# A change to a kernel

A Trainium2 kernel in raw Bass. Each change is traced through the code before it is run; then its result is given, and at the end why.

## The inputs

The reference program's inputs, by name, type and shape:

~~~text
x: float32 [8, 512, 1024]
ctx_2048: float32 [8, 512, 1024]
g_xattn: float32 [1]
g_ffn: float32 [1]
L0_xattn_ssm_kernel: float32 [64, 1024]
L0_xattn_D: float32 [64]
L0_ffn_G: float32 [1024, 8]
L0_ffn_gate_w: float32 [8, 128, 1024]
L0_ffn_up_w: float32 [8, 128, 1024]
L0_ffn_down_w: float32 [8, 1024, 128]
L0_ffn_lora_A: float32 [8, 16, 1024]
L0_ffn_lora_B: float32 [8, 1024, 16]
~~~

## The kernel

This version passes the check below. Parts that the changes do not touch are left out, as marked.

~~~python
from contextlib import ExitStack
import concourse.bass as bass
from concourse import mybir
F32 = mybir.dt.float32
F32R = mybir.dt.float32r
ALU = mybir.AluOpType
ACT = mybir.ActivationFunctionType
AX = mybir.AxisListType
P = 128
B, CH, L = 8, 512, 1024
HD = 8
NH = CH // HD
HT = 2
CT = HT * HD
NT = CH // CT
NC = L // P
IB = HD * B
WR = IB + IB // 2
ND = 4
YC = ND * IB + IB // 2
# ... lines 21 to 30 left out
HALF = 512
E, F, R = 8, 128, 16
# ... lines 33 to 35 left out
WQ = E * WC // NT
BQ = R * L // P * E // NT
WT = WQ + BQ
TOKENS = NT * P
GT = 4
LANDED = 32 * NT // E
SLOTS = 2 * TOKENS // P + E - 1
SG = SLOTS + 1
# ... lines 44 to 55 stand in the diff
    eng.wait_ge(routed.split, done + 1)
    V.tensor_scalar(routed.row_i[:, :, part], routed.block_i[:, :, part], P - 1, None, ALU.bitwise_and).then_inc(routed.split, 1)
    eng.wait_ge(routed.split, done + 2)
    V.tensor_scalar(routed.block_i[:, :, part], routed.block_i[:, :, part], P.bit_length() - 1, None,
                    ALU.logical_shift_right).then_inc(routed.split, 1)
# ... lines 61 to 72 stand in the diff
    def __init__(self, nc, ctx, g_xattn, g_ffn, ident, order, utri, ones, iota, grid, number):
        sb = lambda n, s: ctx.enter_context(nc.sbuf_tensor("const_" + n, s, F32))
        self.g_xattn, self.g_ffn = sb("g_xattn", [P, 1]), sb("g_ffn", [P, 1])
        self.ident, self.utri, self.ones = sb("ident", [P, P]), sb("utri", [P, P]), sb("ones", [P, P])
        self.order = sb("order", [P, E])
        self.iota = sb("iota", [P, P])
        self.grid = sb("grid", [P, SG])
        self.number = sb("number", [P, NT + 1])
        self.first = [(self.ident, ident), (self.g_xattn, g_xattn), (self.g_ffn, g_ffn)]
        self.later = [(self.order, order), (self.utri, utri), (self.ones, ones), (self.iota, iota),
                      (self.grid, grid), (self.number, number)]
class Chosen:
    def __init__(self, nc, ctx):
        sb = lambda n, s, dt=F32: ctx.enter_context(nc.sbuf_tensor(n, s, dt))
# ... lines 87 to 95 left out
class Weights:
    def __init__(self, nc, ctx):
        sb = lambda n, s, dt=F32: ctx.enter_context(nc.sbuf_tensor(n, s, dt))
        self.lb = ctx.enter_context(nc.sbuf_tensor("lora_b", [P, 2, L], F32R))
# ... lines 100 to 104 left out
        sb = lambda n, s, dt=F32: ctx.enter_context(nc.sbuf_tensor(n, s, dt))
# ... lines 106 to 108 left out
        part = bass.AP(tensor=w_d.tensor, offset=w_d.offset + NT // E * e * P * WT + WQ,
                       ap=[[WT, P], [P * WT, NT // E], [1, BQ]])
# ... lines 111 to 115 left out
    def load(self, eng, whi_d, wlo_d, e, singly=False):
# ... lines 117 to 129 left out
        eng.indirect_dma_start(out=self.buffer[k % NB][:], out_offset=None, in_=normed_d,
                               in_offset=bass.IndirectOffsetOnAxis(ap=keep.token[:, k:k + 1], axis=0)) \
            .then_inc(self.landed[k % NB], 16)
class Routed:
    def __init__(self, nc, ctx):
        sb = lambda n, s, dt=F32: ctx.enter_context(nc.sbuf_tensor(n, s, dt))
        I32 = mybir.dt.int32
        self.early, self.late = slice(0, TE), slice(TE, NT)
        self.rows_hi = [sb(f"kvhi{h}", [P, NC, YC], F32R) for h in range(HT)]
        self.rows_lo = [sb(f"kvlo{h}", [P, NC, YC], F32R) for h in range(HT)]
        self.scores, self.weight = sb("scores", [P, NT, E]), sb("weight", [P, NT, 2 * E])
        self.one_hot = sb("one_hot", [P, 2, NT, E])
        self.chosen, self.sums = sb("chosen", [P, NT, E], F32R), sb("sums", [P, E], F32R)
        self.place = sb("place", [P, 2, NT])
        self.row_i, self.block_i = sb("row_i", [P, 2, NT], I32), sb("block_i", [P, 2, NT], I32)
        self.row, self.block = sb("row_f", [P, 2, NT]), sb("block_f", [P, 2, NT])
        self.both = sb("utri_ones", [P, 2 * P], F32R)
        self.utri, self.ones = self.both[:, 0:P], self.both[:, P:2 * P]
        self.before = sb("before", [P, E, E])
# ... lines 149 to 163 stand in the diff
        sb = lambda n, s, dt=F32: ctx.enter_context(nc.sbuf_tensor(n, s, dt))
        sem = lambda n: ctx.enter_context(nc.semaphore(n))
        x_nat = [sb(f"x_nat{p}", [P, L]) for p in range(2)]
        x_new = [sb(f"x_new{p}", [P, L]) for p in range(2)]
        xn = sb("xn", [P, L])
        cT = [sb(f"cT{p}", [P, HT, NC, WR]) for p in range(2)]
        qT = [sb(f"qT{p}", [P, HT, NC, WR]) for p in range(2)]
# ... lines 171 to 182 left out
        ident, gate = constants.ident, constants.g_xattn
# ... lines 184 to 195 left out
        dcol = sb("dcol", [NH, 1])
        gt = sb("gt", [P, 1])
        epsc = sb("epsc", [P, 1])
# ... lines 199 to 210 left out
        Y = [ctx.enter_context(nc.psum_tensor(f"Y{s}", [P, 2, HALF], F32)) for s in range(2)]
        OP = ctx.enter_context(nc.psum_tensor("OP", [P, L], F32))
# ... lines 213 to 223 stand in the diff
        k_sum = sem("k_sum")
        khi_done, klo_done = sem("khi_done"), sem("klo_done")
# ... lines 226 to 238 left out
        shared_ready, common_done = sem("shared_ready"), sem("common_done")
        joined = sem("joined")
        y_ready = sem("y_ready")
        z_done = sem("z_done")
# ... lines 243 to 262 left out
        xt_ready = sem("xt_ready")
        q_done = sem("q_done")
        es = sem("early_step")
        early_exp, early_counted = sem("early_exp"), sem("early_counted")
        sums_ready = sem("sums_ready")
# ... lines 268 to 274 stand in the diff
        stored = [lambda i: 8 * i, lambda i: 8 * i - 8]
        with nc.Block() as block:
            @block.sync
            def _(eng):
                eng.dma_start(krow, k_d).then_inc(k_in, 16)
                eng.dma_start(dcol[:], dskip_d).then_inc(k_in, 16)
# ... lines 281 to 305 left out
                def body(i, p, first=False, last=False):
                    if not first and not last:
                        eng.wait_ge(kv_done, 4 * i)
                        eng.dma_start(cT[1 - p][:], c_d[i + 1]).then_inc(c_in[1 - p], 16)
                    if not first:
                        eng.wait_ge(res_done, i)
                    if not last:
                        eng.dma_start(x_nat[1 - p][:], x_d[i + 1]).then_inc(x_in[1 - p], 16)
                    if not first:
                        eng.dma_start(out_d[i - 1], x_new[1 - p][:]).then_inc(x_out[1 - p], 16)
                    if not last:
                        eng.wait_ge(y_ready, 8 * i + 4)
                        windows(2 * i + 2, 0)
                    if not first:
                        eng.wait_ge(n2_done, i)
                        eng.dma_start(normed_d[i - 1, :, 0:L], n2[1 - p][:]).then_inc(n2_out[1 - p], 16)
                    eng.wait_ge(wlo_done, i + 1)
                    if not last:
                        eng.dma_start(w_raw[:], w_d[i + 1]).then_inc(w_in, 16)
                    eng.dma_start(whi_d[i], w_hi[:].bitcast(F32)).then_inc(w_out, 16)
                    eng.dma_start(wlo_d[i], w_lo[:].bitcast(F32)).then_inc(w_out, 16)
                    if not last:
                        eng.wait_ge(y_ready, 8 * i + 8)
                        windows(2 * i + 3, 1)
# ... lines 330 to 351 left out
            def _(eng):
# ... lines 353 to 380 left out
                def low_difference(n, h):
                    eng.wait_ge(diffhi_done, n + 1)
                    nc.gpsimd.tensor_tensor(diff_lo[h][:], diff[:], diff_hi[h][:].bitcast(F32),
                                            ALU.subtract).then_inc(difflo_done[h], 1)
                def low_w(i):
                    eng.wait_ge(whi_done, i + 1)
                    nc.gpsimd.tensor_tensor(w_lo[:], w_raw[:], w_hi[:].bitcast(F32), ALU.subtract).then_inc(wlo_done, 1)
# ... lines 388 to 395 left out
                def route_early():
# ... lines 397 to 411 stand in the diff
                    if not last:
                        head(i + 1, 1 - p, 0, 16 * (k + 1 + p))
                body(0, 0, 0)
# ... lines 415 to 422 left out
            def _(eng):
                def squares(n, p, h):
# ... lines 425 to 505 left out
                def take_small(i):
# ... lines 507 to 511 left out
                    nc.scalar.copy(gated[0:2 * E, :], XP[0:2 * E, 0:2 * P]).then_inc(small_done, 1)
                eng.wait_ge(k_sum, 1)
                nc.scalar.copy(krow_hi, krow).then_inc(khi_done, 1)
                eng.wait_ge(ks_sum, 1)
                nc.scalar.copy(ksum_hi, ksum).then_inc(kshi_done, 1)
                eng.wait_ge(const_in, 64)
                nc.scalar.activation(gt[:], gate[:], ACT.Tanh).then_inc(gate_ready, 1)
                nc.scalar.activation(routed.gate[:], constants.g_ffn[:], ACT.Tanh).then_inc(routed.gate_done, 1)
                nc.scalar.copy(ag_parts[:, :, 0, :], ag[:]).then_inc(ag_split, 1)
                root(0, 0, 16)
# ... lines 522 to 529 stand in the diff
                    high_w(i)
                    if not first:
                        normalize2(i - 1, 1 - p)
                    if not (isinstance(i, int) and i < 2):
                        take_small(i - 2)
                    if not last:
# ... lines 536 to 543 stand in the diff
                        high_n2(i - 1)
# ... lines 545 to 560 stand in the diff
                high_n2(NT - 1)
# ... lines 562 to 568 stand in the diff
                def multiply(i, p, h, n):
                    s, r = n % 2, ORDER[n]
                    idx = 8 * i + 4 * h + n
                    eng.wait_ge(y_ready, idx + 1)
# ... lines 573 to 577 left out
                    if n in (1, 2):
                        eng.wait_ge(common_done, 2 * i + h + 1)
                        nc.vector.tensor_tensor(y, y, common[h][:], (ALU.add, ALU.subtract)[n - 1]).then_inc(joined, 1)
# ... lines 581 to 620 left out
                def take_lr(i):
                    eng.wait_ge(turned, i + 1)
                    at = slice(i, i + 1) if isinstance(i, int) else bass.ds(i, 1)
                    to = logits[:, at, :].rearrange("p o n -> p (o n)")
                    nc.vector.tensor_reduce(to, view(XP[:], [[1, E], [P, 2], [E, 2]], HALF), AX.XY, ALU.add).then_inc(lr_done, 1)
# ... lines 626 to 642 left out
                nc.vector.tensor_tensor(ag_parts[:, :, 1, :], ag[:], ag_parts[:, :, 0, :].bitcast(F32), ALU.subtract).then_inc(ag_split, 1)
                n = [0]
                V = nc.vector
                def link(ins, name=None):
                    n[0] += 1
                    step_at[name] = n[0]
                    ins.then_inc(es, 1)
                    eng.wait_ge(es, n[0])
# ... lines 651 to 689 stand in the diff
                        residual(i - 1, 1 - p)
                    multiply(i, p, 0, 1)
                    total(i, p, 0, 1)
                    if not first:
                        invert2(i - 1)
                    multiply(i, p, 0, 2)
                    total(i, p, 0, 2)
                    multiply(i, p, 0, 3)
                    total(i, p, 0, 3)
                    if not (isinstance(i, int) and i < 2):
                        take_lr(i - 2)
                    if not last:
# ... lines 702 to 737 stand in the diff
                    w = slice(d * P, (d + 1) * P)
# ... lines 739 to 741 left out
                def shared(i, h):
# ... lines 743 to 748 left out
                    for a in range(2):
                        for c in range(2):
                            mm = block(OP[:, a * HALF:a * HALF + YC], t_hi[h], t_lo[h], 4 + a - c, diff_hi[h], diff_lo[h], c,
# ... lines 752 to 775 left out
                def transpose_x(i):
# ... lines 777 to 781 left out
                    for c in range(NC):
                        mm = nc.tensor.transpose(XP[:, c * P:(c + 1) * P], xn[:, c * P:(c + 1) * P], ident[:])
                    mm.then_inc(xt_ready, 1)
                def transpose_o(i, p):
                    eng.wait_ge(sum_done, 8 * i + 8)
                    eng.wait_ge(common_done, min(2 * i + 3, 2 * NT) if isinstance(i, int) else 2 * i + 3)
                    for c in range(NC):
                        mm = nc.tensor.transpose(OP[:, c * P:(c + 1) * P], oT[p][:, c, :], ident[:])
                    mm.then_inc(o_ready, 1)
                def transpose_n2(i, p):
# ... lines 792 to 796 left out
                    for c in range(NC):
                        mm = nc.tensor.transpose(XP[:, c * P:(c + 1) * P], n2[p][:, c * P:(c + 1) * P], ident[:])
                    mm.then_inc(n2t_ready, 1)
                def project(i):
                    eng.wait_ge(n2lo_done, i + 1)
                    eng.wait_ge(q_done, min(i + 3, NT) if isinstance(i, int) else i + 3)
                    for c in range(NC):
                        mm = nc.tensor.matmul(XP[0:2 * E, 0:2 * P], ag_parts[:, c].rearrange("p o n -> p (o n)"),
                                              n2_parts[:, c].rearrange("p o n -> p (o n)"), start=c == 0, stop=c == NC - 1)
                    mm.then_inc(ag_ready, 1)
                def turn(i):
                    eng.wait_ge(small_done, i + 1)
                    for half in range(2):
                        mm = nc.tensor.transpose(XP[:, HALF + half * P:HALF + (half + 1) * P],
                                                 gated[:, half * P:(half + 1) * P], ident[:])
# ... lines 812 to 819 stand in the diff
                    conv(i, 0, 1)
                    conv(i, 0, 2)
                    if not (isinstance(i, int) and i < 2):
                        project(i - 2)
                    conv(i, 0, 3)
                    shared(i, 1)
                    if not (isinstance(i, int) and i < 2):
                        turn(i - 2)
                    conv(i, 1, 0)
                    if not first:
                        transpose_n2(i - 1, 1 - p)
                    conv(i, 1, 1)
                    conv(i, 1, 2)
                    if not last:
                        transpose_x(i + 1)
                    conv(i, 1, 3)
# ... lines 836 to 867 stand in the diff
def route_tokens(nc, ctx, keep, routed, weights, rows, logits, constants, normed_d, whi_d, wlo_d, bhi_d, blo_d, weight_d, spare_d):
    sb = lambda n, s, dt=F32: ctx.enter_context(nc.sbuf_tensor(n, s, dt))
    sem = lambda n: ctx.enter_context(nc.semaphore(n))
    ps = lambda n, s: ctx.enter_context(nc.psum_tensor(n, s, F32))
    I32 = mybir.dt.int32
    order, iota, grid, number = constants.order, constants.iota, constants.grid, constants.number
    early, late = routed.early, routed.late
    sc, one_hot = routed.scores[:, late], routed.one_hot
    ta, tb = sb("ta", [P, TL, E]), sb("tb", [P, TL, E])
    chosen = sb("late_chosen", [P, TL, E], F32R)
    col, top = sb("col", [P, TL]), [sb(f"top{c}", [P, TL]) for c in range(2)]
    nt, end = sb("nt", [P, E]), sb("end", [P, E])
    begin = sb("begin", [P, E])
# ... lines 881 to 890 stand in the diff
    need_i = sb("need_i", [P, NB, SG], I32)
    CNT, IDX = ps("CNT", [P, HALF]), ps("IDX", [P, HALF])
    UNUSED = ps("UNUSED", [P, HALF])
    TOT = CNT[:, TL * E:(TL + 1) * E]
    weighted = sem("late_weighted")
# ... lines 896 to 900 left out
    token_done = sem("token_done")
# ... lines 902 to 911 stand in the diff
        def link(ins, name=None):
            n[0] += 1
            at[name] = n[0]
            ins.then_inc(rt, 1)
            eng.wait_ge(rt, n[0])
        def tokens(c):
# ... lines 918 to 923 stand in the diff
        eng.wait_ge(ex_done, 1)
        link(V.tensor_reduce(col[:], sc, AX.X, ALU.add))
        link(V.reciprocal(col[:], col[:]))
        link(V.tensor_tensor(sc, sc, tokens(col[:]), ALU.mult))
        for c, left in enumerate((sc, ta[:])):
            oh = one_hot[:, c, late]
# ... lines 930 to 937 left out
        link(V.tensor_tensor(chosen[:], one_hot[:, 0, late], one_hot[:, 1, late], ALU.add), "chosen")
# ... lines 939 to 942 left out
        link(V.tensor_scalar(nti[:], TOT, float(P - 1), float(P), ALU.add, ALU.max))
        link(V.tensor_scalar(nti[:], nti[:], P.bit_length() - 1, None, ALU.logical_shift_right))
        link(V.tensor_copy(nt[:], nti[:]))
# ... lines 946 to 965 stand in the diff
        link(V.tensor_reduce(expert[:], ended[:], AX.X, ALU.add))
# ... lines 967 to 973 left out
        V.tensor_scalar(keep.token[:], IDX[:, 0:SG], -1.0, 0.0, ALU.add, ALU.max).then_inc(token_done, 1)
        link(V.tensor_scalar(spare[:], IDX[:, 0:SG], 0.0, number[:, NT:NT + 1], ALU.is_equal, ALU.mult))
        V.scalar_tensor_tensor(out=keep.dest[:], in0=IDX[:, 0:SG], scalar=-1.0, in1=spare[:], op0=ALU.add,
                               op1=ALU.add)
# ... lines 978 to 986 left out
    def route_sync(eng):
# ... lines 988 to 990 left out
        eng.wait_ge(weighted, 1)
        eng.dma_start(weight_d[:, late], routed.weight[:, late]).then_inc(routed.weight_out, 16)
# ... lines 993 to 999 left out
        eng.wait_ge(keep.tables_done, 1)
# ... lines 1001 to 1027 stand in the diff
        eng.wait_ge(token_done, 1)
        for k in range(NB):
            rows.gather(eng, keep, normed_d, k)
            if k == 1:
                nc.gpsimd.memset(issued[:], 0.0).then_inc(first_rows, 1)
    def route_tensor(eng):
        def idle(count):
# ... lines 1035 to 1063 stand in the diff
    sem = lambda n: ctx.enter_context(nc.semaphore(n))
    ps = lambda n, s: ctx.enter_context(nc.psum_tensor(n, s, F32))
    ident = constants.ident
# ... lines 1067 to 1075 left out
    XT = ps("XU", [P, L])
    GU = [ps(f"GU{p}", [P, HALF]) for p in range(2)]
    D = [ps(f"DD{c}", [P, HALF]) for c in range(2)]
    xt_ready, xhi_done, xlo_done = sem("xt_ready3"), sem("xhi_done3"), sem("xlo_done3")
# ... lines 1080 to 1124 left out
        def slot(k, q, first=False, last=False):
# ... lines 1126 to 1146 left out
        slot(0, 0, first=True)
# ... lines 1148 to 1176 left out
        def slot(k, q, first=False, last=False):
# ... lines 1178 to 1193 left out
        slot(0, 0, first=True)
# ... lines 1195 to 1256 left out
        def slot(k, q, first=False, last=False):
# ... lines 1258 to 1273 left out
        slot(0, 0, first=True)
# ... lines 1275 to 1291 left out
        logits = ctx.enter_context(nc.sbuf_tensor("logits", [P, NT, E], F32))
        constants = Constants(nc, ctx, g1, g2, ident, order, utri, ones, iota, grid, number)
        routed, weights = Routed(nc, ctx), Weights(nc, ctx)
        by_token = normed.rearrange("t p l -> (t p) l")
        weight = by_token.rearrange("(t p) l -> p t l", p=P)[:, :, L:RW]
# ... lines 1297 to 1300 left out
        keep, rows = Chosen(nc, ctx), Rows(nc, ctx)
# ... lines 1302 to 1360 left out
    ins = [nc.dram_tensor("in_" + n, v.shape, mybir.dt.from_np(v.dtype), kind="ExternalInput").ap() for n, v in arrays.items()]
# ... lines 1362 to 1366 left out
~~~

## The check

Each version is built for the chip and then run in the instruction-level simulator with its race detector on. The run must end, and the outputs must be finite and agree with the reference within bounds. A version can fail by a data race, a semaphore race, a deadlock, NaN or inf, wrong values, a read of memory that it has not written, or a refusal by the build. The simulator fills memory that was never written with NaN and refuses most reads of bytes that still belong to an earlier tile. The race detector takes semaphore waits and drains, with what follows from them, as order. Queue order serves between TensorE's matmuls and transposes, except in the row-tile case below; on another engine it does not order a compute instruction's write after an earlier compute instruction's read, whatever the distance. It also counts as data races, when nothing orders them, two engines on one PSUM bank and 32-partition quadrant, reads included; two matmuls from different row tiles of one tiling mode into one bank and quadrant; and two Pool instructions in which different Q7 cores both read or both write the same 16 partitions, the cores being counted from each operand's start partition. A wait on an engine's compute instruction covers its earlier compute instructions. Most reads of SBUF or PSUM bytes last written under another tensor's name are refused, padding included.

## Change 1, to the kernel above

~~~diff
--- before.py
+++ after.py
@@ -44,12 +44,12 @@
 RW = L + 2 * E
 NB = 4
 BACK = SLOTS // NB
-TE = NT - 3
+TE = 22
+TG = -(-TE // GT)
 TL = NT - TE
 def keep_busy(nc, out, weights, moving, count):
     for _ in range(count):
         nc.tensor.matmul(out, weights, moving, start=True, stop=True)
-FIRST_ROWS = ((1, 0), (0, 1))
 def split_places(nc, eng, routed, part, done):
     V = nc.vector
     V.tensor_copy(routed.block_i[:, :, part], routed.place[:, :, part]).then_inc(routed.split, 1)
@@ -61,12 +61,24 @@
     V.tensor_copy(routed.row[:, :, part], routed.row_i[:, :, part]).then_inc(routed.cast, 1)
     eng.wait_ge(routed.split, done + 3)
     V.tensor_copy(routed.block[:, :, part], routed.block_i[:, :, part]).then_inc(routed.blocks, 1)
-def number_rows(engine, routed, constants, c, half, within):
-    tiles = [t for t in range(half * NT // 2, (half + 1) * NT // 2) if within.start <= t < within.stop]
-    for t in tiles:
+ROWS = [(c, t) for c in range(2) for t in range(TE)]
+LATE = [(c, t) for c in range(2) for t in range(TE, NT)]
+ACT_ROWS, DVE_ROWS = ROWS[:28], ROWS[28:]
+ACT_LATE, DVE_LATE, POOL_LATE = LATE[:8], LATE[8:16], LATE[16:]
+def number_rows(engine, routed, constants, rows, done):
+    for c, t in rows:
         ins = engine.tensor_scalar(routed.numbered(c, t), constants.iota[:], routed.row[:, c, t:t + 1],
                                    constants.number[:, t:t + 1], ALU.is_equal, ALU.mult)
-    ins.then_inc(routed.rows_done[c][half], 1)
+    ins.then_inc(done, 1)
+def square_rows(nc, routed, constants, squares, rows, done):
+    for n, (c, t) in enumerate(rows):
+        ins = nc.scalar.activation(squares[:, n, :], constants.iota[:], ACT.Square, bias=routed.row[:, c, t:t + 1], scale=-1.0)
+    ins.then_inc(done, 1)
+def clip_rows(nc, routed, constants, squares, rows, done):
+    for n, (c, t) in enumerate(rows):
+        ins = nc.scalar.activation(routed.numbered(c, t), squares[:, n, :], ACT.Relu, bias=constants.number[:, t:t + 1],
+                                   scale=-2.0 * TOKENS)
+    ins.then_inc(done, 1)
 def view(ap, dims, shift=0):
     return bass.AP(tensor=ap.tensor, offset=ap.offset + shift, ap=[list(ap.ap[0])] + [list(d) for d in dims])
 class Constants:
@@ -149,15 +161,16 @@
         self.gate = sb("gt2", [P, 1])
         sem = lambda n: ctx.enter_context(nc.semaphore(n))
         self.gate_done = sem("gate2_done")
-        self.rows_done = [[sem(f"rows_done{c}{half}") for half in range(2)] for c in range(2)]
+        self.rows_act, self.rows_dve, self.rows_pool = sem("rows_act"), sem("rows_dve"), sem("rows_pool")
         self.placed = sem("placed")
         self.cleared = sem("cleared")
         self.cast, self.split, self.blocks = sem("cast"), sem("split"), sem("blocks")
         self.weight_out = sem("weight_out")
     def numbered(self, c, t):
-        half, at = t // (NT // 2), t % (NT // 2)
-        rows = (self.rows_hi, self.rows_lo)[half][c][:].rearrange("p c y -> p (c y)")
-        return rows[:, at * P:(at + 1) * P]
+        n = c * TE + t if t < TE else 2 * TE + c * TL + t - TE
+        held = NC * YC // P
+        tensor = (self.rows_hi[0], self.rows_lo[0], self.rows_hi[1], self.rows_lo[1])[n // held]
+        return tensor[:].rearrange("p c y -> p (c y)")[:, n % held * P:(n % held + 1) * P]
 def attend(nc, logits, constants, routed, weights, weight_d, bhi_d, blo_d, x_d, c_d, k_d, dskip_d, ag_d, w_d, khi_d, klo_d, kshi_d, kslo_d, out_d, normed_d, whi_d, wlo_d):
     ctx = ExitStack()
     with ctx:
@@ -213,11 +226,11 @@
         XP = ctx.enter_context(nc.psum_tensor("XP", [P, L], F32))
         shared_y = view(OP[:], [[HALF, 2], [1, YC]])
         early, late = routed.early, routed.late
-        free = qT[0][:].rearrange("p h c w -> p (h c w)")
-        left, mark, product = [free[:, n * TE * E:(n + 1) * TE * E].rearrange("p (t e) -> p t e", e=E) for n in range(3)]
-        ranked = free[:, 3 * TE * E:5 * TE * E].rearrange("p (c t e) -> p c t e", c=2, e=E)
-        best = routed.place[:, 0, early]
-        CNT = Y[0][:, 0, 0:NT * E]
+        left, mark, product = [sb(n, [P, TE, E]) for n in ("left", "mark", "product")]
+        ranked = sb("early_ranked", [P, 2, TE, E])
+        best = sb("best", [P, TE])
+        apart = xn[:].rearrange("p (n r) -> p n r", r=P)
+        CNT = Y[0][:, 0, YC:YC + TG * GT * E]
         later_in = sem("later_in")
         const_in = sem("const_in")
         k_in = sem("k_in")
@@ -268,7 +281,8 @@
         weighted, weight_zero = sem("weighted"), sem("weight_zero")
         less_done, sums_done = sem("less_done"), sem("sums_done")
         chosen_zero, product_done = sem("chosen_zero"), sem("product_done")
-        groups = sb("groups", [P, NT // GT, E], F32R)
+        groups = sb("groups", [P, TG, E], F32R)
+        row_squares = sem("row_squares")
         step_at = {}
         def kernel_window(d, n, row, width):
             return bass.AP(tensor=d.tensor, offset=n * row, ap=[[1, P], [1, width]])
@@ -397,15 +411,12 @@
                     eng.wait_ge(routed.gate_done, 1)
                     nc.gpsimd.memset(weights.lb[:].bitcast(F32), 0.0).then_inc(weights.lb_zero, 1)
                     nc.gpsimd.memset(routed.weight[:, late], 0.0).then_inc(routed.cleared, 1)
-                    nc.gpsimd.memset(routed.chosen[:, late].bitcast(F32), 0.0).then_inc(chosen_zero, 1)
                     eng.wait_ge(sums_done, 1)
                     nc.gpsimd.tensor_tensor(product[:], routed.scores[:, early], routed.chosen[:, early].bitcast(F32),
                                             ALU.mult).then_inc(product_done, 1)
-                    eng.wait_ge(routed.cast, 1)
-                    for c, half in FIRST_ROWS:
-                        number_rows(nc.gpsimd, routed, constants, c, half, early)
                 head(0, 0, 0, 16)
                 nc.gpsimd.memset(routed.weight[:, early], 0.0).then_inc(weight_zero, 1)
+                nc.gpsimd.memset(routed.chosen[:, TE:TG * GT].bitcast(F32), 0.0).then_inc(chosen_zero, 1)
                 def body(i, p, k, last=False):
                     head(i, p, 1, 16 * (k + 1))
                     low_w(i)
@@ -522,8 +533,18 @@
                 normalize(0, 0)
                 head(0, 0, 0)
                 take_q(0, 0)
-                def body(i, p, k, first=False, last=False):
+                def square(n):
+                    if n > 1:
+                        eng.wait_ge(routed.rows_act, n - 1)
+                    square_rows(nc, routed, constants, apart[:, n % 2 * 4:n % 2 * 4 + 4], ACT_ROWS[4 * n:4 * n + 4], row_squares)
+                def clip(n):
+                    eng.wait_ge(row_squares, n + 1)
+                    clip_rows(nc, routed, constants, apart[:, n % 2 * 4:n % 2 * 4 + 4], ACT_ROWS[4 * n:4 * n + 4], routed.rows_act)
+                def body(i, p, k, first=False, last=False, weigh=False):
                     take_common(2 * i, 0)
+                    if weigh:
+                        eng.wait_ge(less_done, 1)
+                        nc.scalar.activation(routed.scores[:, early], routed.scores[:, early], ACT.Exp).then_inc(early_exp, 1)
                     head(2 * i + 1, p, 1)
                     if not first:
                         root2(i - 1, 1 - p)
@@ -536,8 +557,11 @@
                         root(i + 1, 1 - p, 16 * (k + 1 + p))
                     take_common(2 * i + 1, 1)
                     if last:
-                        eng.wait_ge(less_done, 1)
-                        nc.scalar.activation(routed.scores[:, early], routed.scores[:, early], ACT.Exp).then_inc(early_exp, 1)
+                        eng.wait_ge(routed.cast, 1)
+                        eng.wait_ge(xt_ready, NT)
+                        square(0)
+                        eng.wait_ge(y_ready, 8 * NT - 4)
+                        clip(0)
                     if not last:
                         head(2 * i + 2, 1 - p, 0)
                     if not first:
@@ -545,16 +569,27 @@
                     if not last:
                         normalize(i + 1, 1 - p)
                         take_q(i + 1, 1 - p)
+                eng.wait_ge(later_in, 16 * len(constants.later))
+                nc.scalar.copy(routed.utri, constants.utri[:]).then_inc(sums_ready, 1)
+                nc.scalar.copy(routed.ones, constants.ones[:]).then_inc(sums_ready, 1)
                 body(0, 0, 0, first=True)
                 body(1, 1, 0)
-                with eng.Fori(1, NT // 2 - 1) as k:
+                with eng.Fori(1, NT // 2 - 4) as k:
                     for p in range(2):
                         body(2 * k + p, p, k)
+                body(NT - 8, 0, NT // 2 - 4)
+                body(NT - 7, 1, NT // 2 - 4, weigh=True)
+                body(NT - 6, 0, NT // 2 - 3)
+                body(NT - 5, 1, NT // 2 - 3)
+                body(NT - 4, 0, NT // 2 - 2)
+                body(NT - 3, 1, NT // 2 - 2)
                 body(NT - 2, 0, NT // 2 - 1)
                 body(NT - 1, 1, NT // 2 - 1, last=True)
-                nc.scalar.copy(routed.utri, constants.utri[:]).then_inc(sums_ready, 1)
-                nc.scalar.copy(routed.ones, constants.ones[:]).then_inc(sums_ready, 1)
-                nc.scalar.activation(dcol[:], epsc[0:NH, :], ACT.Sqrt)
+                for n in range(1, len(ACT_ROWS) // 4, 2):
+                    square(n)
+                    square(n + 1)
+                    clip(n)
+                    clip(n + 1)
                 take_small(NT - 2)
                 root2(NT - 1, 1)
                 normalize2(NT - 1, 1)
@@ -562,7 +597,7 @@
                 nc.scalar.activation(dcol[:], epsc[0:NH, :], ACT.Exp)
                 eng.wait_ge(weight_zero, 1)
                 eng.wait_ge(product_done, 1)
-                nc.scalar.mul(routed.weight[:, early, 0:E], product, routed.gate[:, 0:1]).then_inc(weighted, 1)
+                nc.scalar.mul(routed.weight[:, early, 0:E], product[:], routed.gate[:, 0:1]).then_inc(weighted, 1)
                 take_small(NT - 1)
             @block.vector
             def _(eng):
@@ -651,39 +686,50 @@
                 def tokens(c):
                     return c.rearrange("p (t o) -> p t o", o=1).to_broadcast([P, TE, E])
                 sc = routed.scores[:, early]
-                def start_early():
-                    link(V.tensor_reduce(best, logits[:, early], AX.X, ALU.max))
-                    V.tensor_tensor(sc, logits[:, early], tokens(best), ALU.subtract).then_inc(less_done, 1)
-                def scale_early():
+                def less_than_best():
+                    link(V.tensor_reduce(best[:], logits[:, early], AX.X, ALU.max))
+                    V.tensor_tensor(sc, logits[:, early], tokens(best[:]), ALU.subtract).then_inc(less_done, 1)
+                def scale():
                     eng.wait_ge(early_exp, 1)
-                    link(V.tensor_reduce(best, sc, AX.X, ALU.add))
-                    link(V.reciprocal(best, best))
-                    link(V.tensor_tensor(sc, sc, tokens(best), ALU.mult))
-                def choose_early(c):
-                    src, oh = (sc, left)[c], routed.one_hot[:, c, early]
-                    link(V.tensor_reduce(best, src, AX.X, ALU.max))
-                    link(V.tensor_tensor(mark, src, tokens(best), ALU.is_equal))
-                    link(V.tensor_tensor(mark, mark, constants.order[:].rearrange("p (o e) -> p o e", o=1)
+                    link(V.tensor_reduce(best[:], sc, AX.X, ALU.add))
+                    link(V.reciprocal(best[:], best[:]))
+                    link(V.tensor_tensor(sc, sc, tokens(best[:]), ALU.mult))
+                def choose(c):
+                    src, oh = (sc, left[:])[c], routed.one_hot[:, c, early]
+                    link(V.tensor_reduce(best[:], src, AX.X, ALU.max))
+                    link(V.tensor_tensor(mark[:], src, tokens(best[:]), ALU.is_equal))
+                    link(V.tensor_tensor(mark[:], mark[:], constants.order[:].rearrange("p (o e) -> p o e", o=1)
                                          .to_broadcast([P, TE, E]), ALU.mult))
-                    link(V.tensor_reduce(best, mark, AX.X, ALU.max))
-                    link(V.tensor_tensor(oh, mark, tokens(best), ALU.is_equal))
-                    if c == 0:
-                        link(V.scalar_tensor_tensor(out=left, in0=oh, scalar=-2.0, in1=sc, op0=ALU.mult, op1=ALU.add))
-                def count_early():
+                    link(V.tensor_reduce(best[:], mark[:], AX.X, ALU.max))
+                    link(V.tensor_tensor(oh, mark[:], tokens(best[:]), ALU.is_equal))
+                def choose_first():
+                    choose(0)
+                    link(V.scalar_tensor_tensor(out=left[:], in0=routed.one_hot[:, 0, early], scalar=-2.0, in1=sc,
+                                                op0=ALU.mult, op1=ALU.add))
+                def choose_second():
+                    choose(1)
+                def count():
                     link(V.tensor_tensor(routed.chosen[:, early], routed.one_hot[:, 0, early], routed.one_hot[:, 1, early], ALU.add))
                     eng.wait_ge(chosen_zero, 1)
                     with nc.allow_low_precision("counts up to 32 are exact"):
-                        link(V.tensor_reduce(groups[:], routed.chosen[:].bitcast(F32).rearrange("p (g t) e -> p g e t", t=GT), AX.X, ALU.add), "chosen")
+                        link(V.tensor_reduce(groups[:], routed.chosen[:, 0:TG * GT].bitcast(F32).rearrange("p (g t) e -> p g e t", t=GT), AX.X, ALU.add), "chosen")
                         V.tensor_reduce(routed.sums[:], groups[:].bitcast(F32).rearrange("p g e -> p e g"), AX.X, ALU.add).then_inc(sums_done, 1)
-                def place_early():
+                def pick_counts(i):
+                    eng.wait_ge(y_ready, 8 * i + 1)
                     eng.wait_ge(early_counted, 1)
-                    link(V.tensor_tensor(ranked, routed.one_hot[:, :, early],
+                    link(V.tensor_tensor(ranked[:], routed.one_hot[:, :, early],
                                          CNT[:, 0:TE * E].rearrange("p (o t e) -> p o t e", o=1, e=E).to_broadcast([P, 2, TE, E]), ALU.mult))
-                    link(V.tensor_reduce(routed.place[:, :, early], ranked, AX.X, ALU.add))
+                def place():
+                    link(V.tensor_reduce(routed.place[:, :, early], ranked[:], AX.X, ALU.add))
                     split_places(nc, eng, routed, early, 0)
-                def body(i, p, k, first=False, last=False, starts=False):
+                    link(V.tensor_tensor(routed.before[:], constants.iota[:, 0:E].rearrange("p (o e) -> p o e", o=1).to_broadcast([P, E, E]),
+                                         constants.iota[:, 0:E].rearrange("p (e o) -> p e o", o=1).to_broadcast([P, E, E]),
+                                         ALU.is_lt))
+                def body(i, p, k, first=False, last=False, route=None, picks=False):
                     if not first:
                         total(i - 1, 1 - p, 1, 3)
+                    if picks:
+                        pick_counts(i)
                     multiply(i, p, 0, 0)
                     total(i, p, 0, 0)
                     if not first:
@@ -702,36 +748,38 @@
                         invert(i + 1)
                     multiply(i, p, 1, 0)
                     total(i, p, 1, 0)
-                    if starts:
-                        start_early()
                     if not first:
                         low_n2(i - 1)
                     multiply(i, p, 1, 1)
                     total(i, p, 1, 1)
+                    if route is not None:
+                        route()
                     multiply(i, p, 1, 2)
                     total(i, p, 1, 2)
                     multiply(i, p, 1, 3)
                 body(0, 0, 0, first=True)
                 body(1, 1, 0)
-                with eng.Fori(1, NT // 2 - 1) as k:
+                with eng.Fori(1, NT // 2 - 4) as k:
                     for p in range(2):
                         body(2 * k + p, p, k)
-                body(NT - 2, 0, NT // 2 - 1, starts=True)
+                eng.wait_ge(later_in, 16 * len(constants.later))
+                body(NT - 8, 0, NT // 2 - 4, route=less_than_best)
+                body(NT - 7, 1, NT // 2 - 4, route=scale)
+                body(NT - 6, 0, NT // 2 - 3, route=choose_first)
+                body(NT - 5, 1, NT // 2 - 3, route=choose_second)
+                body(NT - 4, 0, NT // 2 - 2, route=count)
+                body(NT - 3, 1, NT // 2 - 2, picks=True)
+                body(NT - 2, 0, NT // 2 - 1, route=place)
                 body(NT - 1, 1, NT // 2 - 1, last=True)
                 total(NT - 1, 1, 1, 3)
-                scale_early()
+                number_rows(nc.vector, routed, constants, DVE_ROWS[:4], routed.rows_dve)
                 residual(NT - 1, 1)
-                choose_early(0)
+                take_lr(NT - 2)
+                number_rows(nc.vector, routed, constants, DVE_ROWS[4:9], routed.rows_dve)
                 invert2(NT - 1)
-                choose_early(1)
-                count_early()
-                take_lr(NT - 2)
+                number_rows(nc.vector, routed, constants, DVE_ROWS[9:], routed.rows_dve)
                 low_n2(NT - 1)
-                place_early()
                 take_lr(NT - 1)
-                link(V.tensor_tensor(routed.before[:], constants.iota[:, 0:E].rearrange("p (o e) -> p o e", o=1).to_broadcast([P, E, E]),
-                                     constants.iota[:, 0:E].rearrange("p (e o) -> p e o", o=1).to_broadcast([P, E, E]),
-                                     ALU.is_lt))
             @block.tensor
             def _(eng):
                 def block(out, w_hi, w_lo, d, m_hi, m_lo, c, start=False, stop=False):
@@ -812,8 +860,24 @@
                     mm.then_inc(turned, 1)
                 eng.wait_ge(const_in, 64)
                 transpose_x(0)
-                def body(i, p, first=False, last=False):
+                def count():
+                    eng.wait_ge(sums_ready, 2)
+                    eng.wait_ge(es, step_at["chosen"])
+                    by_group = routed.chosen[:, 0:TG * GT].rearrange("p (g t) e -> p g t e", t=GT)
+                    nc.tensor.matmul(CNT, routed.utri, routed.chosen[:, 0:TG * GT].rearrange("p t e -> p (t e)"), start=True, stop=False)
+                    grouped = CNT.rearrange("p (g t e) -> p g t e", t=GT, e=E)
+                    for s in range(1, GT):
+                        nc.tensor.matmul(grouped[:, :, s:GT, :], routed.ones, by_group[:, :, 0:GT - s, :], start=False, stop=False)
+                    for s in range(1, TG):
+                        mm = nc.tensor.matmul(grouped[:, s:TG], routed.ones,
+                                              groups[:, 0:TG - s, :].rearrange("p g (o e) -> p g o e", o=1)
+                                              .to_broadcast([P, TG - s, GT, E]), start=False, stop=s == TG - 1)
+                    mm.then_inc(early_counted, 1)
+                def body(i, p, first=False, last=False, counts=False):
                     shared(i, 0)
+                    if counts:
+                        eng.wait_ge(z_done, 8 * i - 1)
+                        count()
                     conv(i, 0, 0)
                     if not first:
                         transpose_o(i - 1, 1 - p)
@@ -836,32 +900,23 @@
                 body(0, 0, first=True)
                 eng.wait_ge(ag_split, 2)
                 body(1, 1)
-                with eng.Fori(1, NT // 2 - 1) as k:
+                with eng.Fori(1, NT // 2 - 2) as k:
                     for p in range(2):
                         body(2 * k + p, p)
+                body(NT - 4, 0)
+                body(NT - 3, 1, counts=True)
                 body(NT - 2, 0)
                 body(NT - 1, 1, last=True)
                 eng.wait_ge(z_done, 8 * NT - 1)
                 def idle(count):
                     keep_busy(nc, Y[0][:, 1, 0:2 * P], t_hi[0][:, 0:P], t_hi[0][:, 0:2 * P], count)
-                idle(40)
+                idle(33)
                 transpose_o(NT - 1, 1)
                 project(NT - 2)
                 turn(NT - 2)
-                idle(30)
+                idle(26)
                 transpose_n2(NT - 1, 1)
-                eng.wait_ge(sums_ready, 2)
-                eng.wait_ge(es, step_at["chosen"])
-                nc.tensor.matmul(CNT, routed.utri, routed.chosen[:].rearrange("p t e -> p (t e)"), start=True, stop=False)
-                grouped = CNT.rearrange("p (g t e) -> p g t e", t=GT, e=E)
-                by_group = routed.chosen[:].rearrange("p (g t) e -> p g t e", t=GT)
-                for s in range(1, GT):
-                    nc.tensor.matmul(grouped[:, :, s:GT, :], routed.ones, by_group[:, :, 0:GT - s, :], start=False, stop=False)
-                for s in range(1, NT // GT):
-                    mm = nc.tensor.matmul(grouped[:, s:NT // GT], routed.ones,
-                                          groups[:, 0:NT // GT - s, :].rearrange("p g (o e) -> p g o e", o=1)
-                                          .to_broadcast([P, NT // GT - s, GT, E]), start=False, stop=s == NT // GT - 1)
-                mm.then_inc(early_counted, 1)
+                idle(16)
                 project(NT - 1)
                 idle(3)
                 turn(NT - 1)
@@ -881,10 +936,10 @@
     nti = sb("nti", [P, E], I32)
     sums = sb("late_sums", [P, E, E])
     ranked = sb("ranked", [P, 2, TL, E])
-    opening = sb("opening", [P, 2 * NT, E])
+    opening = [sb("opening", [P, 2, TE, E]), sb("late_opening", [P, 2, TL, E])]
     slot = sb("slot_f", [P, 2, NT])
     is_slot = sb("is_slot", [P, 2, NT, SG], F32R)
-    squares = sb("squares", [P, NT // 2, P])
+    squares = sb("squares", [P, len(ACT_LATE), P])
     ended = sb("ended", [P, SG, E])
     expert, spare = sb("expert", [P, SG]), sb("spare", [P, SG])
     began, last, shift = sb("began", [P, SG]), sb("last", [P, SG]), sb("shift", [P, NB, SG])
@@ -902,10 +957,10 @@
     idx_done = sem("idx_done")
     squared = sem("squared")
     begin_done = sem("begin_done")
-    slots_done = [[sem(f"slots_done{c}{half}") for half in range(2)] for c in range(2)]
+    slots_done = sem("slots_done")
     spare_out = keep.spare_out
     at = {}
-    PIECES = (1, 0), (0, 1), (1, 1), (0, 0)
+    PIECES = (0, slice(0, 8)), (0, slice(8, TE)), (1, slice(0, TE))
     def route_vector(eng):
         n = [0]
         V = nc.vector
@@ -918,6 +973,16 @@
             return c.rearrange("p (t o) -> p t o", o=1).to_broadcast([P, TL, E])
         def experts(c):
             return c.rearrange("p (o e) -> p o e", o=1).to_broadcast([P, TL, E])
+        def open_slots(part, n, have):
+            link(V.tensor_tensor(opening[n][:], one_hot[:, :, part],
+                                 begin[:].rearrange("p (c t e) -> p c t e", c=1, t=1).to_broadcast([P, 2, part.stop - part.start, E]), ALU.mult))
+            link(V.tensor_reduce(slot[:, :, part], opening[n][:], AX.X, ALU.add))
+            eng.wait_ge(routed.blocks, have)
+            link(V.tensor_tensor(slot[:, :, part], slot[:, :, part], routed.block[:, :, part], ALU.add))
+        def compare(c, part):
+            dims = [P, part.stop - part.start, SG]
+            return V.tensor_tensor(is_slot[:, c, part], slot[:, c, part].rearrange("p (t o) -> p t o", o=1).to_broadcast(dims),
+                                   grid[:].rearrange("p (o s) -> p o s", o=1).to_broadcast(dims), ALU.is_equal)
         lg = logits[:, late]
         link(V.tensor_reduce(col[:], lg, AX.X, ALU.max))
         link(V.tensor_tensor(sc, lg, tokens(col[:]), ALU.subtract), "logits")
@@ -946,20 +1011,19 @@
         link(V.tensor_tensor(sums[:], routed.before[:], nt[:].rearrange("p (o e) -> p o e", o=1).to_broadcast([P, E, E]), ALU.mult))
         link(V.tensor_reduce(begin[:], sums[:], AX.X, ALU.add))
         V.tensor_tensor(end[:], begin[:], nt[:], ALU.add).then_inc(begin_done, 1)
+        open_slots(early, 0, 1)
+        for c, part in PIECES[:2]:
+            compare(c, part).then_inc(slots_done, 1)
         link(V.tensor_tensor(ranked[:], one_hot[:, :, late],
                              CNT[:, 0:TL * E].rearrange("p (o t e) -> p o t e", o=1, e=E).to_broadcast([P, 2, TL, E]), ALU.mult))
         link(V.tensor_reduce(routed.place[:, :, late], ranked[:], AX.X, ALU.add))
         split_places(nc, eng, routed, late, 3)
-        link(V.tensor_tensor(opening[:], one_hot[:].rearrange("p c t e -> p (c t) e"),
-                             begin[:].rearrange("p (o e) -> p o e", o=1).to_broadcast([P, 2 * NT, E]), ALU.mult))
-        link(V.tensor_reduce(slot[:].rearrange("p c t -> p (c t)"), opening[:], AX.X, ALU.add))
-        eng.wait_ge(routed.blocks, 2)
-        link(V.tensor_tensor(slot[:], slot[:], routed.block[:], ALU.add))
-        for c, half in PIECES:
-            part = slice(half * NT // 2, (half + 1) * NT // 2)
-            V.tensor_tensor(is_slot[:, c, part], slot[:, c, part].rearrange("p (t o) -> p t o", o=1).to_broadcast([P, NT // 2, SG]),
-                            grid[:].rearrange("p (o s) -> p o s", o=1).to_broadcast([P, NT // 2, SG]),
-                            ALU.is_equal).then_inc(slots_done[c][half], 1)
+        compare(*PIECES[2]).then_inc(slots_done, 1)
+        eng.wait_ge(routed.cast, 2)
+        number_rows(V, routed, constants, DVE_LATE, routed.rows_dve)
+        open_slots(late, 1, 2)
+        for c in range(2):
+            compare(c, late).then_inc(slots_done, 1)
         eng.wait_ge(begin_done, 1)
         link(V.tensor_tensor(ended[:], grid[:].rearrange("p (s o) -> p s o", o=1).to_broadcast([P, SG, E]),
                              end[:].rearrange("p (o e) -> p o e", o=1).to_broadcast([P, SG, E]), ALU.is_ge))
@@ -1001,27 +1065,18 @@
     def route_scalar(eng):
         eng.wait_ge(rt, at["logits"])
         nc.scalar.activation(sc, sc, ACT.Exp).then_inc(ex_done, 1)
-        tiles = range(NT // 2)
-        for part in (tiles[:8], tiles[8:]):
-            for t in part:
-                ins = nc.scalar.activation(squares[:, t, :], iota[:], ACT.Square, bias=routed.row[:, 0, t:t + 1], scale=-1.0)
-            ins.then_inc(squared, 1)
         eng.wait_ge(rt, at["weights"])
         eng.wait_ge(routed.cleared, 1)
         nc.scalar.mul(routed.weight[:, late, 0:E], tb[:], routed.gate[:, 0:1]).then_inc(weighted, 1)
-        for n, part in enumerate((tiles[:8], tiles[8:])):
-            eng.wait_ge(squared, n + 1)
-            for t in part:
-                ins = nc.scalar.activation(routed.numbered(0, t), squares[:, t, :], ACT.Relu, bias=number[:, t:t + 1],
-                                           scale=-2.0 * TOKENS)
-        ins.then_inc(routed.rows_done[0][0], 1)
+        eng.wait_ge(routed.cast, 2)
+        square_rows(nc, routed, constants, squares, ACT_LATE, squared)
+        eng.wait_ge(squared, 1)
+        clip_rows(nc, routed, constants, squares, ACT_LATE, routed.rows_act)
     def route_gpsimd(eng):
-        number_rows(nc.gpsimd, routed, constants, 1, 1, early)
-        eng.wait_ge(routed.cast, 2)
-        number_rows(nc.gpsimd, routed, constants, 0, 1, late)
-        number_rows(nc.gpsimd, routed, constants, 1, 1, late)
         for b in range(NB):
             eng.dma_start(keep.opened[0:1, b, :], normed_d[0:1, 0:E]).then_inc(keep.scattered[b], 16)
+        eng.wait_ge(routed.cast, 2)
+        number_rows(nc.gpsimd, routed, constants, POOL_LATE, routed.rows_pool)
         eng.wait_ge(routed.weight_out, 32)
         for b in range(NB):
             eng.wait_ge(keep.scattered[b], 16)
@@ -1035,29 +1090,34 @@
             keep_busy(nc, UNUSED[:, 0:2 * P], routed.ones, routed.both[:], count)
         nc.tensor.matmul(CNT[:, 0:(TL + 1) * E], routed.ones, routed.sums[:].rearrange("p (o e) -> p o e", o=1)
                          .to_broadcast([P, TL + 1, E]), start=True, stop=False)
-        idle(25)
+        idle(30)
         eng.wait_ge(rt, at["chosen"])
         for s in range(TL):
             nc.tensor.matmul(CNT[:, (s + 1) * E:(TL + 1) * E], routed.ones,
                              chosen[:, s].rearrange("p (o e) -> p o e", o=1).to_broadcast([P, TL - s, E]), start=False, stop=False)
         nc.tensor.matmul(CNT[:, 0:TL * E], routed.utri, chosen[:].rearrange("p t e -> p (t e)"), start=False,
                          stop=True).then_inc(cnt_done, 1)
-        waits = {(1, 0): 1, (0, 1): 1, (1, 1): 1, (0, 0): 1}
-        first = True
-        idle(40)
-        for c, half in PIECES:
-            eng.wait_ge(routed.rows_done[c][half], waits[c, half])
-            eng.wait_ge(slots_done[c][half], 1)
-            for t in range(half * NT // 2, min((half + 1) * NT // 2, TE)):
-                nc.tensor.matmul(IDX[:, 0:SG], routed.numbered(c, t), is_slot[:, c, t, :], start=first, stop=False)
-                first = False
-        for c in range(2):
-            eng.wait_ge(routed.rows_done[c][1], 2)
-            for t in range(TE, NT):
-                mm = nc.tensor.matmul(IDX[:, 0:SG], routed.numbered(c, t), is_slot[:, c, t, :], start=False,
-                                      stop=c == 1 and t == NT - 1)
+        def listed(c, t, first=False, last=False):
+            return nc.tensor.matmul(IDX[:, 0:SG], routed.numbered(c, t), is_slot[:, c, t, :], start=first, stop=last)
+        idle(34)
+        eng.wait_ge(routed.rows_act, len(ACT_ROWS) // 4)
+        eng.wait_ge(routed.rows_dve, 3)
+        for n, (c, part) in enumerate(PIECES):
+            eng.wait_ge(slots_done, n + 1)
+            for t in range(part.start, part.stop):
+                listed(c, t, first=n == 0 and t == 0)
+        eng.wait_ge(slots_done, 5)
+        eng.wait_ge(routed.rows_dve, 4)
+        for c, t in DVE_LATE:
+            listed(c, t)
+        eng.wait_ge(routed.rows_pool, 1)
+        for c, t in POOL_LATE:
+            listed(c, t)
+        eng.wait_ge(routed.rows_act, len(ACT_ROWS) // 4 + 1)
+        for c, t in ACT_LATE:
+            mm = listed(c, t, last=(c, t) == ACT_LATE[-1])
         mm.then_inc(idx_done, 1)
-        idle(55)
+        idle(48)
     return route_sync, route_gpsimd, route_scalar, route_vector, route_tensor
 def experts_on_slots(nc, ctx, keep, constants, weights, rows, whi_d, wlo_d, bhi_d, blo_d, normed_d, rows_d):
     sb = lambda n, s, dt=F32: ctx.enter_context(nc.sbuf_tensor(n, s, dt))
~~~

### Trace

1. Hunks in order, with NT = 512/16 = 32.
 - TE goes from 29 to 22, TL becomes 10 and TG 6.
 - Row numbering becomes lists: ACT_ROWS 28, DVE_ROWS 16, LATE split 8/8/4. `square_rows` and `clip_rows` are new.
 - `numbered` is remapped over the four kv tensors. The `rows_done` grid becomes `rows_act`, `rows_dve`, `rows_pool`.
 - `left`, `mark`, `product`, `ranked`, `best` get their own SBUF. `apart` views `xn`. CNT moves to columns 288..480 of bank 0 of Y[0].
 - Pool zeroes `chosen[22:24]` at the start and loses its row numbering in `route_early`.
 - ACT copies utri/ones first, runs Exp in body 25, and squares and clips at the end.
 - DVE spreads the early routing over tiles 24 to 30. PE counts in body 29.
 - `route_tokens` has a split `opening`, a single `slots_done`, and a new matmul order.

2. Does `numbered` stay in bounds and cover each pair once? `held` = 8*288/128 = 18, so 18*128 = 2304 fills a tensor exactly. Early n runs 0..43 and late n runs 44..63; 63//18 = 3 and 63%18 = 9. ACT_ROWS take n 0..27 (hi[0], lo[0]) and DVE_ROWS 28..43 (lo[0], hi[1]). ACT_LATE takes 44..51, DVE_LATE 52..59, POOL_LATE 60..63. No slot is shared.

3. Do new row writes overtake convolution reads? `clip(0)` follows `wait_ge(y_ready, 8 * NT - 4)`, which is 252, so idx 251 (tile 31, h=0, n=3) is complete. In `attend`, ACT's clips write only the h=0 tensors. The conv body is left out, but the kv tensors are named per h, and the printed `shared` reads `diff_hi`/`diff_lo`. DVE starts after `total(NT - 1, 1, 1, 3)`, behind `multiply(31,1,3)`, which waits y_ready 256. Late rows follow cast 2 on ACT and Pool, hence that DVE point too.

4. `apart` reuses `xn`. `eng.wait_ge(xt_ready, NT)` means `transpose_x(31)`, issued in PE body 30, has finished reading. Trips: `square(0)` fills half 0. `square(1)` fills half 1. `square(2)` waits rows_act 1, so `clip(0)` has read half 0. `square(3)` waits 2. `square(6)` waits 5, set by `clip(4)`. Each `clip(n)` waits row_squares n+1. Whether `root2` uses `xn` as scratch is in lines left out; nothing printed shows it.

5. Is the clip arithmetic right? Where row equals iota, Relu gives number. Elsewhere it is at most number − 8192, and number is at most 4096, so the result is 0. This agrees with `is_equal, mult`.

6. Are the early logits complete? The DVE Fori runs k = 1..11, tiles 2..23, and body 24 has taken `take_lr(22)` before its route call. Tiles 0..21 were written by body 23, and the waits of `multiply` and `total` lie between. `less_than_best` sets less_done. ACT waits for it in body 25, and DVE `scale` waits `early_exp` in body 25 after ACT's early position. DVE body 24 needs ACT only through body 24, so no cycle arises.

7. Scratch order: each `best`/`mark`/`left` step passes through `link`. The unlinked subtraction reading `best` is covered by less_done, then early_exp, before `best` is rewritten. `chosen[22:24]` comes from Pool, with `chosen_zero` awaited. `groups` reads 0:24 as 6×4. Columns 24..31 are unwritten, but every printed reader stops at `TG * GT` or `early`.

8. PE count in body 29: `wait_ge(z_done, 8 * i - 1)` = 231, so idx 230 (tile 28, h=1, n=2), the last user of Y[0], is consumed. `sums_ready` 2 comes from the ACT prologue; `es` "chosen" comes from DVE body 28 before `multiply(28,1,2)`. All can be met.

9. Does conv(29,0,0) destroy the counts? It shares bank 0, and its first matmul clears the written bits. The Trainium skill's PSUM page says that only bits are cleared and unwritten bytes keep their data, readable by VectorE. The conv takes columns 0..287 (YC), CNT begins at 288, and the count group is finished by then. `pick_counts` waits y_ready 233 and early_counted. The next PE write to Y[0] is conv(29,0,2), which must wait for the z_done of `multiply(29,0,0)`, behind the count read in DVE order. A wait on the compute instruction of `multiply` covers that earlier read; `link` waits for its completion too. No bank conflict.

10. `place` runs in body 30. Cast reaches 1, and ACT waits on it in body 31 after `take_common(63, 1)`. DVE reaches `place` without needing ACT body 31. The y_ready 252 wait lies behind `shared(31,1)` already consumed, so it adds no cycle. `link(before)` follows the row copy, so DVE `number_rows` reads finished rows.

11. Tail order: ACT clips, then `take_small(30)`, then `root2(31)`. DVE runs `residual(31)`, `take_lr(30)`, `invert2(31)`. PE runs `project(30)`, `turn(30)`, `transpose_n2(31)`. turn(30) needs take_small(30), which needs project(30), which needs `low_n2(30)` from DVE body 31. The chain is acyclic. `product` on Pool follows sums_done.

12. `later_in`: ACT now waits 96 before body 0. The six DMAs' issue point is left out. If sync issued them only after its body 0, which waits y_ready 4, ACT would never reach `take_common` and everything would stop. No printed line puts them there.

13. `route_tokens`: TOT is CNT 80:88, and the matmuls over (s+1)*8..88 fit one bank. `open_slots(early, 0, 1)` uses [P,2,22,8], three free dims. Its multiply, reduce and add are linked; blocks 1 is already set. Compares raise slots_done to 1, 2, 3, then 5 after the late pair. PE waits 1, 2, 3, 5, all from one engine's increments in order. rows_act reaches 7 in `attend`, 8 late; rows_dve 3 then 4; rows_pool 1. The pieces give 44 matmuls and the lists 20, with start only on (0,0) and stop on (0,29).

14. Pool now issues the `opened` DMAs before cast 2. They read token 0 of `normed_d`. Pool's sums_done wait lies long after tile 0's store, through reuse of `n2`. New SBUF is about 3.6 KB in `attend`, while `squares` shrinks by 4 KB in the other scope; the total cannot be formed.

15. Weighing: no printed line yields a fault. The riskiest new access is the count left in Y[0] across conv(29,0,0), closed by the YC offset with `wait_ge(y_ready, 8 * i + 1)` and the z_done wait on `multiply`. Remaining doubt: where the later constants are issued, any other use of `xn`, and space. The forecast is a pass.

Verdict before the run: it passes the check (chance of passing: 72 in 100).

### Result

The version passed the check.

## Why change 1 passed

A near version failed with a data race:

~~~text
PsumBankConflict: PSUM bank conflict (core 0): DVE READ(Y0) and the earlier PE WRITE(Y0) both use PSUM bank 0, partitions 0-31, and nothing orders them: the earlier instruction is PE instruction #6534 and engine DVE is only synchronized with PE instructions through #6509.
Prior Instruction I-4258 :  PE Matmult out=[dt.float32@Y0_set+416:[[1024, 128], [1, 64]]] in=[dt.float32r@groups_set:[[48, 128], [8, 2], [0, 4], [1, 8]], dt.float32r@utri_ones_set+128:[[256, 128], [1, 128]]] start_tensor_calc=False stop_tensor_calc=False tile_size=(128, 128) tile_position=(0, 0) 
[cut]
~~~

From that version to this one (the hunks that bear on the fault; 5 others are left out):

~~~diff
--- before.py
+++ after.py
@@ -709,17 +715,20 @@
                         link(V.tensor_reduce(groups[:], routed.chosen[:, 0:TG * GT].bitcast(F32).rearrange("p (g t) e -> p g e t", t=GT), AX.X, ALU.add), "chosen")
                         V.tensor_reduce(routed.sums[:], groups[:].bitcast(F32).rearrange("p g e -> p e g"), AX.X, ALU.add).then_inc(sums_done, 1)
-                def rank():
+                def pick_counts(i):
+                    eng.wait_ge(y_ready, 8 * i + 1)
                     eng.wait_ge(early_counted, 1)
                     link(V.tensor_tensor(ranked[:], routed.one_hot[:, :, early],
                                          CNT[:, 0:TE * E].rearrange("p (o t e) -> p o t e", o=1, e=E).to_broadcast([P, 2, TE, E]), ALU.mult))
+                def place():
                     link(V.tensor_reduce(routed.place[:, :, early], ranked[:], AX.X, ALU.add))
-                def place():
                     split_places(nc, eng, routed, early, 0)
                     link(V.tensor_tensor(routed.before[:], constants.iota[:, 0:E].rearrange("p (o e) -> p o e", o=1).to_broadcast([P, E, E]),
                                          constants.iota[:, 0:E].rearrange("p (e o) -> p e o", o=1).to_broadcast([P, E, E]),
                                          ALU.is_lt))
-                def body(i, p, k, first=False, last=False, route=None):
+                def body(i, p, k, first=False, last=False, route=None, picks=False):
                     if not first:
                         total(i - 1, 1 - p, 1, 3)
+                    if picks:
+                        pick_counts(i)
                     multiply(i, p, 0, 0)
                     total(i, p, 0, 0)
@@ -760,5 +769,5 @@
                 body(NT - 5, 1, NT // 2 - 3, route=choose_second)
                 body(NT - 4, 0, NT // 2 - 2, route=count)
-                body(NT - 3, 1, NT // 2 - 2, route=rank)
+                body(NT - 3, 1, NT // 2 - 2, picks=True)
                 body(NT - 2, 0, NT // 2 - 1, route=place)
                 body(NT - 1, 1, NT // 2 - 1, last=True)
@@ -866,7 +875,8 @@
                     mm.then_inc(early_counted, 1)
                 def body(i, p, first=False, last=False, counts=False):
+                    shared(i, 0)
                     if counts:
+                        eng.wait_ge(z_done, 8 * i - 1)
                         count()
-                    shared(i, 0)
                     conv(i, 0, 0)
                     if not first:
~~~

The rule, from the PSUM page and the check: two engines on one bank and 32-partition quadrant must be ordered, disjoint columns included. CNT shares bank 0 of Y[0] with the convolutions.

In the near version `count()` stood ahead of `shared(i, 0)` and waited only for `sums_ready` and `es`. The DVE raises the "chosen" step before `multiply(28, 1, 2)`, so nothing held the count back until that read of Y[0] was over. The message's PE write at `Y0_set+416` is the `s = 4` matmul: 288 + 4·32 = 416, and its group count 6 − 4 matches `[8, 2]`. The DVE read is likely `multiply(28, 1, 2)`, index 8·28 + 4 + 2 = 230. It is not `rank`, whose `early_counted` wait covers the `s = 4` write.

Here `eng.wait_ge(z_done, 8 * i - 1)` gives 231, one past index 230, so that read is over before the count.

The counts' own read needed care as well. `rank` ran late in body 29, when later convolutions could write bank 0 (not run as a separate failure). Now `pick_counts` waits `y_ready` 233, so conv(29, 0, 0) is over, and `link` completes the read before `multiply(29, 0, 0)`. The wait that holds back the next write to Y[0] is in lines left out.

On a chip. No chip run of this version is shown, and a pass in the simulator leaves that open.

The trace in hindsight. The forecast was right. Step 8 decided it by closing `wait_ge(z_done, 8 * i - 1)` = 231 on index 230; step 9 closed the read of the counts. Steps 3 (convolution operands), 4 (other uses of `xn`), 9 (convolution width, start flag and z_done wait), 12 (issue of the later constants) and 14 (tile 0's store) rested on left-out lines. The pass settles, for the simulator, the open doubts of steps 4, 12 and 14: no conflict on `xn`, no stall on the `later_in` wait, and the space fits.

To carry over. When matmuls of a side computation borrow spare columns of a PSUM bank that a pipeline still uses, check that a wait covers the other engine's last read of that bank before them, and that the result is read after one of the pipeline's writes to the bank is over and before the next can start, from columns that those writes leave alone.
